# A change to a kernel

A Trainium2 kernel in raw Bass. Each change is traced through the code before it is run; then its result is given, and at the end why.

## The inputs

The reference program's inputs, by name, type and shape:

~~~text
L0_attn_x: float32 [16, 256, 128]
L0_attn_norm_w: float32 [128]
L0_attn_Win: float32 [128, 256]
L0_attn_b_in: float32 [256]
L0_attn_conv_w: float32 [256, 1, 4]
L0_attn_conv_b: float32 [256]
L0_attn_A: float32 [256, 16, 16]
L0_attn_Bm: float32 [256, 16, 1]
L0_attn_Cm: float32 [256, 1, 16]
L0_attn_Wout: float32 [256, 128]
L0_attn_b_out: float32 [128]
L0_ffn_router_w: float32 [128, 64]
L0_ffn_shared_gate_w: float32 [128, 64]
L0_ffn_shared_up_w: float32 [128, 64]
L0_ffn_shared_down_w: float32 [64, 128]
L0_ffn_expert_gate_k: float32 [64, 128, 64]
L0_ffn_expert_up_k: float32 [64, 128, 64]
L0_ffn_expert_down_k: float32 [64, 64, 128]
L1_attn_W_charge: float32 [1, 128]
L1_attn_b_charge: float32 [1]
L1_attn_W_shell: float32 [64, 128]
L1_attn_b_shell: float32 [64]
L1_attn_omega: float32 [32, 64]
L1_attn_rff_bias: float32 [32]
L1_attn_W_combine: float32 [64, 320]
L1_attn_W_v: float32 [128, 128]
L1_attn_b_v: float32 [128]
L1_attn_W_out: float32 [128, 128]
L1_attn_b_out: float32 [128]
L1_attn_log_temp: float32 []
L1_ffn_router_w: float32 [8, 128]
L1_ffn_w1: float32 [128, 1024]
L1_ffn_w2: float32 [1024, 128]
L2_attn_Wq: float32 [128, 128]
L2_attn_Wk: float32 [128, 128]
L2_attn_Wv: float32 [128, 128]
L2_attn_Wp: float32 [128, 128]
L2_attn_bp: float32 [128]
L2_attn_conv_w: float32 [128, 3]
L2_attn_conv_b: float32 [128]
L2_ffn_W1: float32 [4, 128, 512]
L2_ffn_b1: float32 [4, 512]
L2_ffn_W2: float32 [4, 512, 128]
L2_ffn_b2: float32 [4, 128]
L2_ffn_Wu: float32 [128, 1]
L2_ffn_bu: float32 [1]
L3_attn_Wk: float32 [128, 128]
L3_attn_Wv: float32 [128, 128]
L3_attn_Wr: float32 [128, 128]
L3_attn_Wo: float32 [128, 128]
L3_attn_time_decay: float32 [128]
L3_attn_time_first: float32 [128]
L3_attn_mix_k: float32 [1, 1, 128]
L3_attn_mix_v: float32 [1, 1, 128]
L3_attn_mix_r: float32 [1, 1, 128]
L3_ffn_Wg: float32 [8, 128, 128]
L3_ffn_Wu: float32 [8, 128, 128]
L3_ffn_Wd: float32 [8, 128, 128]
L3_ffn_Wr: float32 [128, 8]
L3_ffn_temperature: float32 [1]
~~~

## The kernel

This version passes the check below. Parts that the changes do not touch are left out, as marked.

~~~python
from contextlib import ExitStack
import concourse.bass as bass
from concourse import mybir
F32 = mybir.dt.float32
F32R = mybir.dt.float32r
BF16 = mybir.dt.bfloat16
ALU = mybir.AluOpType
ACT = mybir.ActivationFunctionType
AX_X = mybir.AxisListType.X
P = 128
BATCH, SEQ, D = 16, 256, 128
TOKENS = BATCH * SEQ
TILES = TOKENS // P
GROUP = 512
# ... lines 15 to 21 left out
class Chip:
# ... lines 23 to 30 left out
    def spot(self):
        return (self.nc.sbuf_base + 31) // 32 * 32
    def at(self, name, shape, dt, offset):
        return self.nc.alloc_sbuf_tensor_at(name, shape, dt, offset=offset)
# ... lines 35 to 44 left out
def share(k):
    k.x = k.sb("x", [P, TILES, D])
    k.x_at = []
    k.x_at.append(k.spot())
    k.xh = k.sb("xn_hi", [P, BATCH * PADDED], F32R)
    k.x_at.append(k.spot())
    k.xl = k.sb("xn_lo", [P, BATCH * PADDED], F32R)
# ... lines 52 to 64 left out
    k.ypsum = k.ps("ypsum")
    k.turn = k.ps("turn")
# ... lines 67 to 108 left out
def post_copy_scalar(k, act, bias):
    if bias is None:
        act.activation(k.yT[:, :], k.ypsum[:, :], ACT.Copy).then_inc(k.y_copied, 1)
    else:
        act.activation(k.yT[:, :], k.ypsum[:, :], ACT.Identity, bias=bias).then_inc(k.y_copied, 1)
def post_add_tensor(k, pe, n):
# ... lines 115 to 117 left out
    for j in range(GT):
        last = pe.transpose(k.turn[:, j * P:(j + 1) * P], k.yT[:, j * P:(j + 1) * P], k.ident[:, :])
    last.then_inc(k.y_turned, 1)
def post_add_vector(k, dve, n, g):
    x = k.x[:, bass.ds(g * GT, GT), :]
    dve.wait_ge(k.y_turned, n + 1)
    dve.tensor_tensor(x, x, k.turn[:, :].rearrange("p (j d) -> p j d", j=GT), ALU.add).then_inc(k.x_done, 1)
# ... lines 125 to 152 left out
def post_norm_gpsimd(k, pool, n):
    pool.wait_ge(k.moments_done, n + 1)
    pool.tensor_tensor(k.var[:, :], k.moments[:, :, 1], k.eps[:, 0:1].to_broadcast([P, GT]), ALU.add).then_inc(k.var_done, 1)
    pool.wait_ge(k.var_done, n + 1)
    pool.tensor_tensor(k.rstd[:, :], k.var[:, :], k.half_neg[:, 0:1].to_broadcast([P, GT]), ALU.pow)\
        .then_inc(k.rstd_done, 1)
def post_turn_tensor(k, pe, n):
    pe.wait_ge(k.xn_done, n + 1)
    for j in range(GT):
        last = pe.transpose(k.turn[:, j * P:(j + 1) * P], k.xn[:, j, :], k.ident[:, :])
    last.then_inc(k.xn_turned, 1)
def post_turn_scalar(k, act, n, g):
    act.wait_ge(k.xn_turned, n + 1)
    act.activation(lo_hi(k, g)(k.xh), k.turn[:, :].rearrange("p (b s) -> p b s", b=GB), ACT.Copy)\
        .then_inc(k.hi_done, 1)
def post_turn_vector(k, dve, n, g):
    dve.wait_ge(k.hi_done, n + 1)
    view = lo_hi(k, g)
    dve.tensor_tensor(view(k.xl), k.turn[:, :].rearrange("p (b s) -> p b s", b=GB), view(k.xh).bitcast(F32),
# ... lines 172 to 263 left out
def route_scalar(k, act, step, n, g, r):
# ... lines 265 to 270 left out
    if step == 1:
# ... lines 272 to 274 left out
        elif r.kind == "steps":
# ... lines 276 to 286 left out
def top2_vector(k, dve, link, p):
    gt, eq = (k.pair[:, i, :, :].rearrange("p j (e f) -> p j e f", e=8) for i in range(2))
    other = p.unsqueeze(2).to_broadcast([P, GT, 8, 8])
    own = p.unsqueeze(3).to_broadcast([P, GT, 8, 8])
    dve.tensor_tensor(gt, other, own, ALU.is_gt)
    link.then(dve.tensor_tensor(eq, other, own, ALU.is_equal))
    link.then(dve.tensor_tensor(eq, eq, k.lower[:, :, :].unsqueeze(1).to_broadcast([P, GT, 8, 8]), ALU.mult))
# ... lines 294 to 297 left out
def route_vector(k, dve, step, n, g, r):
# ... lines 299 to 317 left out
    def scale(out, values, total, floor, how):
        link.then(dve.tensor_scalar(k.tot[:, :], total, floor, None, how))
        link.then(dve.reciprocal(k.inv[:, :], k.tot[:, :]))
        return dve.tensor_tensor(out, values, k.inv[:, :].unsqueeze(2).to_broadcast([P, GT, e]), ALU.mult)
# ... lines 322 to 337 left out
    if r.kind == "steps":
# ... lines 339 to 347 left out
        link.then(dve.tensor_tensor(pick, k.rank[:, :, 0:4].unsqueeze(2).to_broadcast([P, GT, 4, 4]),
                                    k.turn4[:, :, :].unsqueeze(1).to_broadcast([P, GT, 4, 4]), ALU.mult))
        dve.tensor_reduce(w, pick, AX_X, ALU.add).then_inc(k.parts_done, 1)
    if r.kind == "zone":
# ... lines 352 to 361 left out
        link.then(dve.tensor_tensor(w, w, k.small[:, 2, :].unsqueeze(2).to_broadcast([P, GT, e]), ALU.mult))
# ... lines 363 to 365 left out
    assert link.n == links, (r.kind, link.n)
# ... lines 367 to 397 left out
class Moe:
    def __init__(self, name, kind, chunks, route, unit, sources, shared=None, load=None):
# ... lines 400 to 406 left out
        self.slots = 2 if load else 1
    def allocate(self, k, stack):
# ... lines 409 to 411 left out
        self.raw = k.sb(f"{self.name}_raw", [P, n, self.slots * self.step, P], F32, stack)
# ... lines 413 to 418 left out
        self.loaded = k.loads[:self.slots]
        self.before = k.load_count[:self.slots]
        self.split0 = k.split0
        for load in range(self.load_of(self.all - 1) + 1):
            k.load_count[load % self.slots] += 16 * n
    def load_of(self, c):
        return c // self.step
    def wait_load(self, eng, c):
        load = self.load_of(c)
        slot = load % self.slots
        eng.wait_ge(self.loaded[slot], self.before[slot] + 16 * len(self.sources) * (load // self.slots + 1))
# ... lines 430 to 451 left out
    def load(self, sp, lo_split, after=None):
        for at in range(0, self.all, self.step):
            load = self.load_of(at)
            slot = load % self.slots
            if load >= self.slots:
                sp.wait_ge(lo_split, self.split0 + (load - self.slots + 1) * self.step)
# ... lines 458 to 469 left out
    def pieces(self, c):
        at = c % (self.slots * self.step)
# ... lines 472 to 496 left out
def moe_stage(k, s, load_here=False, bias1=None, b2=None, last=False):
# ... lines 498 to 505 left out
    assert C % RING_A == 0
    with ExitStack() as st:
# ... lines 508 to 522 left out
        def at(g, c):
            return chunk0 + g * C + c
# ... lines 525 to 539 left out
        with nc.Block() as block:
            @block.tensor
            def _(pe):
# ... lines 543 to 561 left out
                def down(g, c):
# ... lines 563 to 567 left out
                    product = mm3(pe, k.ypsum[:, :], s.hi[:, n_down, c, :], s.lo[:, n_down, c, :], ahi[i][:, :], alo[i][:, :],
                                  start=(c == 0), stop=(c == C - 1))
                    product.then_inc(k.down_done, 1)
                    if c == 0 and b2 is not None:
                        pe.matmul(k.ypsum[:, :], b2[:, :], k.weights_t[0:s.route.e, bass.ds(g * GROUP, GROUP)],
# ... lines 573 to 631 left out
            def _(dve):
# ... lines 633 to 665 left out
                def vector_step(k, dve, step, n, g, route):
                    if not last:
                        post_vector(k, dve, step, n, g, route)
                    elif step in (2, 20):
# ... lines 670 to 694 left out
            def _(sp):
# ... lines 696 to 698 left out
                if load_here:
                    def after(load):
# ... lines 701 to 703 left out
                        elif load % 2 == 0 and 2 <= load // 2 < s.units:
# ... lines 705 to 784 left out
def load_attn(k):
# ... lines 786 to 798 left out
    with ExitStack() as early:
# ... lines 800 to 804 left out
        square = ("L1_attn_W_v", "L1_attn_W_out", "L2_attn_Wq", "L2_attn_Wk", "L2_attn_Wv", "L2_attn_Wp",
                  "L3_attn_Wk", "L3_attn_Wv", "L3_attn_Wr", "L3_attn_Wo")
        for name in square:
# ... lines 808 to 832 left out
        bank = [k.ps(f"prep{i}", stack=early) for i in range(5)]
        ev = events(k, "prep", "in tables act turned copied link pe2", early)
        first, others = loads[:len(square)], loads[len(square):]
# ... lines 836 to 956 left out
        self.g, self.first, self.last = g, first, last
# ... lines 958 to 990 left out
def attn1(k, weights):
# ... lines 992 to 995 left out
    with ExitStack() as st:
        sb = lambda name, shape, dt=F32: k.sb(f"at1_{name}", shape, dt, st)
        shell, square = sb("shell", [65, GROUP]), sb("square", [64, GROUP])
# ... lines 999 to 1007 left out
        A = [k.ps(f"at1_bank{i}", stack=st) for i in range(5)]
        route_scratch(k, "at1", st, weights.route)
        ev = events(k, "at1", "shell_psum shell_done proj_done r2_done r_done q_done ang_done phis_done phis_turned "
                    "phisT_done z_psum z_copied phi_done phi_turned phiT_done v_psum vT_done v_turned v_done "
# ... lines 1012 to 1019 left out
        with k.nc.Block() as block:
            prefetch(k, block, weights)
            @block.tensor
            def _(pe):
                def project(g):
                    view = lo_hi(k, g)
                    xh, xl = view(k.xh), view(k.xl)
                    if not isinstance(g, int) or g:
                        pe.wait_ge(ev["z_copied"], g * GT)
                        pe.wait_ge(ev["v_done"], g)
                    mm3(pe, A[0][0:65, :], a["shell_w"][1][:, :], a["shell_w"][2][:, :], xh, xl)\
                        .then_inc(ev["shell_psum"], 1)
                    mm3(pe, A[2][:, :], a["vo_w"][1][:, :], a["vo_w"][2][:, :], xh, xl).then_inc(ev["v_psum"], 1)
                def angles(g):
# ... lines 1034 to 1040 left out
                    for j in range(GT):
                        tile = slice(j * P, (j + 1) * P)
                        last = pe.matmul(A[1][:, 132 + j:133 + j], square[:, tile], a["ones"][0:64, :],
# ... lines 1044 to 1075 left out
                def turn(g):
# ... lines 1077 to 1082 left out
                def attend(g):
                    pe.wait_ge(ev["v_done"], g + 1)
                    pe.wait_ge(k.y_copied, base + g)
                    for b in range(GB):
                        pe.wait_ge(ev["pT_done"], g * GB + b + 1)
                        pe.matmul(k.ypsum[:, b * SEQ:(b + 1) * SEQ], V[:, 2 * b, :], PT[:, b, 0:256],
                                  start=True, stop=False)
                        last = pe.matmul(k.ypsum[:, b * SEQ + P:(b + 1) * SEQ], V[:, 2 * b + 1, :],
# ... lines 1091 to 1095 left out
                def body(p):
# ... lines 1097 to 1102 left out
                    p.part(2, turn)
# ... lines 1104 to 1112 left out
            def _(act):
                def shells(g):
                    act.wait_ge(ev["shell_psum"], g + 1)
                    act.activation(shell[:, :], A[0][0:65, :], ACT.Identity, bias=a["b_shell"][:, 0:1])
                    act.activation(square[:, :], A[0][0:64, :], ACT.Square, bias=a["b_shell"][0:64, 0:1])\
                       .then_inc(ev["shell_done"], 1)
                    act.wait_ge(ev["v_psum"], g + 1)
# ... lines 1120 to 1134 left out
                def values(g):
                    act.wait_ge(ev["v_turned"], g + 1)
                    act.activation(V[:, :, :], A[2][:, :].rearrange("p (j d) -> p j d", j=GT), ACT.Copy)\
                       .then_inc(ev["v_done"], 1)
# ... lines 1139 to 1174 left out
            def _(dve):
# ... lines 1176 to 1178 left out
                def angles(g):
# ... lines 1180 to 1183 left out
                    rr = r[:, :].unsqueeze(2).to_broadcast([P, GT, 32])
                    dve.tensor_tensor(ang[:, :, 0:32], proj, rr, ALU.mult)
                    link.then(dve.tensor_tensor(ang[:, :, 32:64], proj, rr, ALU.mult))
                    link.then(dve.tensor_tensor(ang[:, :, :], ang[:, :, :], a["rff"][:, :].unsqueeze(1)
                                                .to_broadcast([P, GT, 64]), ALU.add))
# ... lines 1189 to 1197 left out
                def features(g):
# ... lines 1199 to 1209 left out
                    assert link.n + 6 == FEATURE_LINKS
# ... lines 1211 to 1219 left out
                def divide(g):
# ... lines 1221 to 1227 left out
                    assert link.n + 4 == ATTEND_LINKS
# ... lines 1229 to 1242 left out
            def _(pool):
                def lengths(g):
                    pool.wait_ge(ev["r2_done"], g + 1)
                    pool.tensor_tensor(r[:, :], r2[:, :], k.half_neg[:, 0:1].to_broadcast([P, GT]), ALU.pow)\
# ... lines 1247 to 1254 left out
def attn2(k, weights):
    a = k.a
    with ExitStack() as st:
# ... lines 1258 to 1266 left out
        A = [k.ps(f"at2_bank{i}", stack=st) for i in range(5)]
        route_scratch(k, "at2", st, weights.route)
        ev = events(k, "at2", "q_psum k_psum v_psum q_low k_low q_exp k_exp q_done k_done vT_done k_turned v_turned "
# ... lines 1270 to 1272 left out
        with k.nc.Block() as block:
            prefetch(k, block, weights)
            @block.tensor
            def _(pe):
# ... lines 1277 to 1283 left out
                def convolve(g):
                    view = lo_hi(k, g)
                    pe.wait_ge(k.y_copied, base + g)
                    for j in range(3):
                        mm3(pe, k.ypsum[:, :], a[f"tap{j}"][1][:, :], a[f"tap{j}"][2][:, :], view(k.xh, j - 1),
                            view(k.xl, j - 1), start=(j == 0), stop=False)
                def turn(g):
                    for i, (name, src, done) in enumerate((("k", pos[1], "k_done"), ("v", vT, "vT_done"))):
                        pe.wait_ge(ev[done], g + 1)
# ... lines 1293 to 1314 left out
                def output(g):
                    pe.wait_ge(ev["att_done"], g + 1)
                    pe.matmul(k.ypsum[:, :], a["wp_t"][:, :], att[:, :], start=False, stop=True).then_inc(k.y_done, 1)
# ... lines 1318 to 1320 left out
                def body(p):
# ... lines 1322 to 1328 left out
                    p.part(0, turn)
# ... lines 1330 to 1334 left out
            def _(act):
                def exponentials(g):
# ... lines 1337 to 1339 left out
                    act.wait_ge(ev["v_psum"], g + 1)
# ... lines 1341 to 1358 left out
            def _(dve):
# ... lines 1360 to 1368 left out
                def state(g):
# ... lines 1370 to 1376 left out
                    dve.tensor_tensor(kv[:, :, :], A[3][:, 0:GB * D].rearrange("p (b d) -> p b d", b=GB),
                                      a["blocks"][:, :].unsqueeze(1).to_broadcast([P, GB, D]), ALU.mult)\
# ... lines 1379 to 1402 left out
def attn3(k, weights):
    a = k.a
    NONE = -1e38
    with ExitStack() as st:
# ... lines 1407 to 1413 left out
        before, after = peak[:, :, 0:SEQ], peak[:, :, 1:SEQ + 1]
        A = [k.ps(f"at3_bank{i}", stack=st) for i in range(3)]
        route_scratch(k, "at3", st, weights.route)
        ev = events(k, "at3", "k_psum v_psum r_psum args_done exps_done out_done link rneg_done v_copied "
# ... lines 1418 to 1428 left out
        with k.nc.Block() as block:
            prefetch(k, block, weights)
            @block.tensor
            def _(pe):
# ... lines 1433 to 1442 left out
                def output(g):
                    pe.wait_ge(ev["out_done"], g + 1)
                    pe.wait_ge(k.y_copied, base + g)
                    pe.matmul(k.ypsum[:, :], a["wo_t"][:, :], out[:, :], start=True, stop=True).then_inc(k.y_done, 1)
# ... lines 1447 to 1459 left out
            def _(act):
                def values(g):
                    act.wait_ge(ev["v_psum"], g + 1)
# ... lines 1463 to 1484 left out
            def _(dve):
# ... lines 1486 to 1489 left out
                def peaks(g):
                    link = Chain(dve, ev["link"], g * LINKS)
                    dve.wait_ge(ev["k_psum"], g + 1)
                    for b in range(GB):
                        last = dve.tensor_tensor_scan(peak[:, b, 1:SEQ + 1], w.to_broadcast([P, SEQ]),
# ... lines 1495 to 1519 left out
                def quotient(g):
# ... lines 1521 to 1530 left out
                    assert link.n == LINKS - 1
# ... lines 1532 to 1552 left out
                    pool.wait_ge(ev["exps_done"], g + 1)
                    pool.tensor_tensor(sv[:, :, :], s2, split(vs[:, :]), ALU.mult).then_inc(ev["sv_done"], 1)
                    link = Chain(pool, ev["pool_link"], g * 2)
                    pool.wait_ge(ev["sv_done"], g + 1)
                    link.then(pool.tensor_tensor(ov[:, :, :], e2, split(vs[:, :]), ALU.mult))
                def numerator(g):
                    link = Chain(pool, ev["pool_link"], g * 2 + 1)
                    pool.wait_ge(ev["num_done"], g + 1)
                    link.then(pool.tensor_tensor(o1[:, :, :], e1, num[:, :, 0:SEQ], ALU.mult))
                    pool.tensor_tensor(o1[:, :, :], o1[:, :, :], ov[:, :, :], ALU.add).then_inc(ev["o1_done"], 1)
                def post(g):
                    post_gpsimd(k, pool, base + g)
                def body(p):
                    p.part(0, exponent)
                    p.part(1, post)
                    p.part(0, products)
                    p.part(0, numerator)
                pipelined(pool, 1, body)
    finish_stage(k, weights.route)
CH, ST = 256, 16
CT = CH // P
PACK = P // ST
PACKS = CH // PACK
CHUNK = 32
CHUNKS = SEQ // CHUNK
QUAD = P // CHUNK
UNITS = CH // QUAD
LEVELS = 5
TRIS = (PACKS + 2) // 3
# ... lines 1582 to 1588 stand in the diff
        wout, b_out = k.sb("ssm_wout", [P, CT, D], F32, st), k.sb("ssm_b_out", [P, 1], F32, st)
        k.turned_at = k.spot()
        turned = k.sb("ssm_turned", [P, 8192], F32, st)
        with ExitStack() as early:
            s = Scan(k, early, wout, b_out, turned)
            with nc.Block() as block:
                scan_loads(k, s, block)
                scan_tensor(k, s, block)
                scan_scalar(k, s, block)
                scan_vector(k, s, block)
                scan_gpsimd(k, s, block)
                load_params(k, block, early)
                build_tables(k, block)
        project(k, s, next_route)
    finish_stage(k, next_route)
class Scan:
    def __init__(self, k, st, wout, b_out, turned):
        nc = k.nc
        self.wout, self.b_out, self.turned = wout, b_out, turned
        sb = lambda name, shape, dt=F32: k.sb(f"ssm_{name}", shape, dt, st)
        self.bias = sb("bias", [P, TAPS, CH])
        self.mask8, self.mask4 = sb("mask8", [P, PACK]), sb("mask4", [P, QUAD])
# ... lines 1611 to 1616 stand in the diff
        self.U = early[:, :].rearrange("p (c j) -> p c j", j=CHUNK)
        self.T0 = early[:, :].rearrange("p (u c j) -> p u c j", c=QUAD, j=CHUNK)
        self.G = self.mix[:, :].rearrange("p (u m) -> p u m", m=P)
        self.F = self.mix[:, :].rearrange("p (g c j) -> p g c j", c=PACK, j=CHUNK)
        self.U2 = self.turned[:, :].rearrange("p (u m) -> p u m", m=P)
        self.yc = self.turned[:, :].rearrange("p (t n) -> p t n", t=CT)
        self.win_hi, self.win_lo = (k.at(f"ssm_win_{x}", [P, TAPS, CH], F32R, k.turned_at + 4096 * i)
# ... lines 1624 to 1631 stand in the diff
        self.turn = k.turn
        self.wide = [k.ps(f"ssm_bank{i}", (P, 1024), stack=st) for i in range(3)]
        self.bank = [self.wide[i // 2][:, 512 * (i % 2):512 * (i % 2 + 1)] for i in range(6)]
# ... lines 1635 to 1641 stand in the diff
        def take(*shape):
            nonlocal at
            n = 1
            for x in shape:
                n *= x
            v = t[:, at:at + n]
            at += n
            if len(shape) == 2:
                v = v.rearrange("p (a b) -> p a b", a=shape[0])
            return v
        self.compact = take(PACKS, ST)
        self.bc = take(2, P)
        self.crep, self.ccol = take(PACKS, ST), take(PACKS)
        self.lc = self.mix[:, 0:PACKS * CHUNK].rearrange("p (g n) -> p g n", n=CHUNK)
        self.h = [take(GT, D) for _ in range(2)]
        self.stats, self.moments = take(TILES, 6), take(TILES, 2)
        self.t1, self.rstd, self.t3, self.t4, self.scale, self.gain, self.shift, self.offset = (take(TILES) for _ in range(8))
        self.one, self.minus, self.eps_rms, self.zero = take(1), take(1), take(1), take(2 * CHUNK)
        self.win, self.norm_w = take(CH), take(1)
        self.taps, self.wraw = take(CH, TAPS), take(TAPS, CH)
        self.conv_b, self.b_in, self.sums, self.diff = take(CH), take(CH), take(TAPS, CH), take(TAPS, CH)
def trio(t):
    return slice(3 * t, min(3 * t + 3, PACKS))
def slots(bank, t, first, n):
    packs = min(3, PACKS - 3 * t)
    return bank[:, 0:480].rearrange("p (i m) -> p i m", i=3)[:, 0:packs, first:first + n]
def by_place(t, g):
    each = GROUP // CHUNK
    return t[:, 0:TOKENS].rearrange("p (j q) -> p j q", q=P)[:, :, g * each:(g + 1) * each]
def from_tokens(bank):
    return bank[:, :].rearrange("p (q j) -> p j q", j=CHUNK)
def chunk_ends(t, d):
    return t[:, (CHUNK - d) * P:(CHUNK - d + 1) * P].rearrange("p (b n) -> p b n", n=CHUNKS)[:, :, 0:CHUNKS - 1]
LN_FIRST, LN_TURN, LN_REST = 19, 22, 23
def scan_loads(k, s, block):
    io, nc, ev = k.io, k.nc, s.ev
# ... lines 1678 to 1680 left out
    def _(sp):
        sp.wait_ge(ev["a_zero"], 2)
        blocks = io["L0_attn_A"].rearrange("(g c) r s -> c r g s", c=PACK)
        for c in range(PACK):
            at = slice(ST * c, ST * (c + 1))
            sp.dma_start(s.A[at, :, at], blocks[c]).then_inc(ev["a_in"], 16)
        for i, name in enumerate(("L0_attn_Bm", "L0_attn_Cm")):
            src = bass.AP(io[name].tensor, 0, [[P, PACKS], [1, P]])
            sp.dma_start(s.bc[0:PACKS, i, :], src).then_inc(ev["bc_in"], 16)
# ... lines 1690 to 1706 left out
        sp.dma_start(s.rows.rearrange("(t p) n -> p t n", p=P)[:, :, 0:CHUNK],
                     s.zero.rearrange("p (t n) -> p t n", t=2)).then_inc(ev["zero_out"], 16)
        rows = s.rows.rearrange("(g c) n -> c g n", c=PACK)[:, :, CHUNK:]
        for i in range(2):
            sp.wait_ge(ev["k_copied"], i + 1)
            sp.dma_start(rows[:, 16 * i:16 * i + 16, :], s.kernel[i].rearrange("c (g n) -> c g n", n=CHUNK))\
# ... lines 1713 to 1716 left out
        for c in range(QUAD):
            src = bass.AP(s.rows.tensor, c * 2 * CHUNK + 1, [[1, CHUNK], [QUAD * 2 * CHUNK, UNITS], [1, CHUNK]])
            sp.dma_start(s.T0c[CHUNK * c:CHUNK * (c + 1), :, :], src).then_inc(ev["t0_in"], 16)
def scan_tensor(k, s, block):
    ev, bank, A, AT = s.ev, s.bank, s.A, s.AT
    turn = [k.turn, k.ypsum]
    @block.tensor
    def _(pe):
        pe.wait_ge(k.consts_done, 5)
        pe.wait_ge(ev["bc_in"], 32)
        for i in range(2):
            last = pe.transpose(k.turn[:, i * PACKS:(i + 1) * PACKS], s.bc[0:PACKS, i, :], k.ident[0:PACKS, 0:PACKS])
        last.then_inc(ev["bc_turned"], 1)
        for q in range(8):
            if q == 0:
                pe.wait_ge(ev["a_in"], 16 * PACK)
            if q >= 4:
                pe.wait_ge(ev["at_copied"], q - 3)
            for i in range(4):
                last = pe.transpose(bank[2 + q % 4][:, i * P:(i + 1) * P], A[:, 4 * q + i, 0:P], k.ident[:, :])
            last.then_inc(ev["at_turned"], 1)
        pe.wait_ge(ev["bc_copied"], 1)
        pe.wait_ge(ev["ac_done"], 1)
        def evicted(n):
            pe.wait_ge(ev["t_copied"], n + 1)
            pe.wait_ge(ev["a_copied"], n + 1)
        def norm(g):
            pe.wait_ge(ev["h_done"], g + 1)
            if g >= 2:
                pe.wait_ge(ev["lo"], g - 1)
            for j in range(GT):
                last = pe.transpose(turn[g % 2][:, j * P:(j + 1) * P], s.h[g % 2][:, j, :], k.ident[:, :])
            last.then_inc(ev["turned"], 1)
        for n in range(ROUNDS):
            level, t = divmod(n, TRIS)
            if n >= LN_TURN and (n - LN_TURN) % 2 == 0 and (n - LN_TURN) // 2 < GROUPS:
                norm((n - LN_TURN) // 2)
            if level == 0:
                pe.wait_ge(ev["at_copied"], (min(3 * t + 3, PACKS) - 1) // 4 + 1)
                if 1 <= n < 3:
                    pe.wait_ge(ev["at_copied"], 2 * n + 4)
            else:
                evicted(n - TRIS)
            if n >= 3:
                evicted(n - 3)
            more = 1 << level
# ... lines 1763 to 1772 stand in the diff
            evicted(n)
        pe.wait_ge(ev["lo"], GROUPS)
        pe.wait_ge(ev["lc_done"], 1)
        for i, out in enumerate((k.ypsum, bank[4])):
            pe.matmul(out[0:PACK, :], s.mask8[:, :], s.lc[:, 16 * i:16 * i + 16, :].rearrange("p g n -> p (g n)"),
                      start=True, stop=True).then_inc(ev["k_psum"], 1)
        pe.wait_ge(ev["win_done"], 1)
        pe.wait_ge(ev["shifted"], 1)
        for i in range(8):
            if i >= 2:
                pe.wait_ge(ev["u_done"], i - 1)
            for at in range(4):
                j = 4 * i + 3 - at
                for m in range(TAPS):
                    if j >= m:
                        x = [t[:, (j - m) * P:(j - m + 1) * P] for t in (k.xh, k.xl)]
                    else:
                        x = [t[:, m - j - 1, :] for t in s.before]
                    last = mm3(pe, s.wide[i % 2][:, at * CH:(at + 1) * CH], *x, s.win_hi[:, m, :],
                               s.win_lo[:, m, :], start=(m == 0), stop=(m == TAPS - 1))
            last.then_inc(ev["u_psum"], 1)
            for e in (2 * i, 2 * i + 1):
                pe.wait_ge(ev["e_pool" if e % 2 else "e_dve"], e // 2 + 1)
                if e == 0:
                    pe.wait_ge(ev["k_copied"], 2)
                if e >= 2:
                    pe.wait_ge(ev["g_copied"], e - 1)
                for v in range(4):
                    last = pe.transpose(bank[4 + e % 2][:, v * P:(v + 1) * P],
                                        s.E[e % E_RING].rearrange("p g c j -> p (g c j)")[:, v * P:(v + 1) * P],
                                        k.ident[:, :])
                last.then_inc(ev["g_turned"], 1)
        def turn_u(r):
            if r >= 3:
                pe.wait_ge(ev["u2_done"], r - 2)
            if r == 2:
                pe.wait_ge(ev["g_copied"], PAIRS)
            out = (k.turn, k.ypsum, bank[5])[r % 3]
            for i in range(4):
                u = 4 * r + i
                last = pe.transpose(out[:, i * P:(i + 1) * P],
                                    s.U[:, QUAD * u:QUAD * (u + 1), :].rearrange("p c j -> p (c j)"), k.ident[:, :])
            last.then_inc(ev["ut_turned"], 1)
        def state(q):
            pe.wait_ge(ev["u2_done"], 2 * q + 2)
            pe.wait_ge(ev["g_copied"], 2 * q + 2)
            if q >= 3:
                pe.wait_ge(ev["v_done"], q - 2)
            for i in range(4):
                for half in range(2):
                    u = 2 * (4 * q + i) + half
                    last = pe.matmul(bank[q % 3][:, i * P:i * P + 112], s.G[:, u, :],
                                     s.U2[:, u, :].rearrange("p (b n) -> p b n", n=CHUNKS)[:, :, 0:CHUNKS - 1],
                                     start=(half == 0), stop=(half == 1))
            last.then_inc(ev["v_psum"], 1)
        pe.wait_ge(ev["u_done"], 8)
        for r in range(16):
            turn_u(r)
            if r >= 4 and r % 2 == 0:
# ... lines 1832 to 1852 stand in the diff
                pe.wait_ge(ev["y_done"], r - 3)
            for i in range(2):
                p = 2 * r + i
# ... lines 1856 to 1876 stand in the diff
            t, first = r // 8, r % 8 * 4
            pe.wait_ge(ev["y_done"], 8 * t + 8)
            if r >= 4:
                pe.wait_ge(ev["yc_dve" if r % 2 else "yc_act"], (r - 4) // 2 + 1)
            out = (bank[3], bank[4], bank[5], k.turn)[r % 4]
            for i in range(4):
                last = pe.transpose(out[:, i * P:(i + 1) * P], s.Y[t][:, :, first + i], k.ident[:, :])
            last.then_inc(ev["yt_turned"], 1)
def finish_y(s, eng, copy, name, parity):
    for r in range(parity, 16, 2):
        t, first = r // 8, r % 8 * 4
        eng.wait_ge(s.ev["yt_turned"], r + 1)
        out = (s.bank[3], s.bank[4], s.bank[5], s.turn)[r % 4]
        to = s.yc[:, t, :].rearrange("p (q j) -> p q j", j=CHUNK)[:, :, first:first + 4]
        copy(to, out[:, :].rearrange("p (i q) -> p q i", i=4)).then_inc(s.ev[name], 1)
def scan_scalar(k, s, block):
    ev, bank, A, AT = s.ev, s.bank, s.A, s.AT
    @block.scalar
    def _(act):
        copy = lambda out, src: act.activation(out, src, ACT.Copy)
        act.dma_start(s.compact, k.io["L0_attn_A"].rearrange("(g c) r s -> (c r) g s", c=PACK)).then_inc(ev["ac_in"], 16)
        for c in range(PACK):
            src = bass.AP(k.io["L0_attn_Cm"].tensor, ST * c, [[0, ST], [ST * PACK, PACKS], [1, ST]])
            act.dma_start(s.crep[ST * c:ST * (c + 1), :, :], src).then_inc(ev["ac_in"], 16)
        act.wait_ge(ev["bc_turned"], 1)
        copy(AT[:, :, P], k.turn[:, 0:PACKS])
        copy(s.ccol, k.turn[:, PACKS:2 * PACKS]).then_inc(ev["bc_copied"], 1)
        for q in range(8):
            act.wait_ge(ev["at_turned"], q + 1)
            copy(AT[:, 4 * q:4 * q + 4, 0:P], bank[2 + q % 4][:, :].rearrange("p (i m) -> p i m", i=4))\
                .then_inc(ev["at_copied"], 1)
        def norm(g):
            if g == 0:
                act.wait_ge(ev["scale_done"], 1)
            if g >= 2:
                act.wait_ge(ev["turned"], g - 1)
            for j in range(GT):
                at = g * GT + j
                last = act.activation(s.h[g % 2][:, j, :], k.x[:, at, :], ACT.Identity, scale=s.scale[:, at:at + 1],
                                      bias=s.offset[:, at:at + 1])
            last.then_inc(ev["h_done"], 1)
        def hi(g):
            act.wait_ge(ev["turned"], g + 1)
            copy(by_place(k.xh, g), from_tokens((k.turn, k.ypsum)[g % 2])).then_inc(ev["hi"], 1)
        for n in range(ROUNDS):
            level, t = divmod(n, TRIS)
            more = 1 << level
            if n >= LN_TURN and (n - LN_TURN) % 2 == 0 and (n - LN_TURN) // 2 < GROUPS:
# ... lines 1925 to 1932 stand in the diff
                norm(g)
        for i, out in enumerate((k.ypsum, bank[4])):
            act.wait_ge(ev["k_psum"], i + 1)
            copy(s.kernel[i], out[0:PACK, :]).then_inc(ev["k_copied"], 1)
        for e in range(PAIRS):
            act.wait_ge(ev["g_turned"], e + 1)
            copy(s.G[:, 4 * e:4 * e + 4, :], bank[4 + e % 2][:, :].rearrange("p (i m) -> p i m", i=4))\
                .then_inc(ev["g_copied"], 1)
        act.wait_ge(ev["u_done"], 8)
        for r in range(16):
# ... lines 1943 to 1954 stand in the diff
    turn = [k.turn, k.ypsum]
    @block.vector
    def _(dve):
        dve.memset(A[:, 0:16, 0:P], 0.0).then_inc(ev["a_zero"], 1)
        for t in s.before:
            dve.memset(t[:, :, 0:P:CHUNKS].bitcast(F32), 0.0)
        dve.wait_ge(k.consts_done, 5)
        dve.tensor_reduce(s.first[:, :], k.ident[:, :].rearrange("p (b n) -> p n b", n=CHUNKS), AX_X, ALU.add)\
           .then_inc(ev["first"], 1)
        dve.wait_ge(ev["ac_in"], 16 * (PACK + 1))
        dve.tensor_tensor(s.crep, s.crep, s.compact, ALU.mult).then_inc(ev["ac_mul"], 1)
        dve.wait_ge(ev["ac_mul"], 1)
        dve.tensor_reduce(A[:, :, P], s.crep, AX_X, ALU.add).then_inc(ev["ac_done"], 1)
        def stats(g):
            dve.wait_ge(k.loads[g], 16)
            for j in range(GT):
                last = dve.bn_stats(s.stats[:, g * GT + j, :], k.x[:, g * GT + j, :])
            last.then_inc(ev["stats"], 1)
        def aggregate():
            dve.wait_ge(ev["stats"], GROUPS)
            for j in range(TILES):
                last = dve.bn_aggr(s.moments[:, j, :], s.stats[:, j, :])
            last.then_inc(ev["aggr"], 1)
        def rest(g):
            dve.wait_ge(ev["hi"], g + 1)
            dve.tensor_tensor(by_place(k.xl, g), from_tokens(turn[g % 2]), by_place(k.xh, g).bitcast(F32), ALU.subtract)\
               .then_inc(ev["lo"], 1)
        def weights():
            dve.wait_ge(ev["par_in"], s.par_total)
# ... lines 1984 to 1990 left out
        def shifted():
            dve.wait_ge(ev["lo"], GROUPS)
            for t, x in zip(s.before, (k.xh, k.xl)):
                for d in range(1, TAPS):
                    last = dve.tensor_copy(t[:, d - 1, :].rearrange("p (b n) -> p b n", n=CHUNKS)[:, :, 1:],
                                           chunk_ends(x, d))
            last.then_inc(ev["shifted"], 1)
        for n in range(ROUNDS):
            level, t = divmod(n, TRIS)
            more = 1 << level
            dve.wait_ge(ev["squared"], n + 1)
            b1 = bank[2 * (n % 3) + 1]
            dve.tensor_copy(A[:, trio(t), P + more:P + 2 * more], slots(b1, t, P, more))
            dve.tensor_copy(A[:, trio(t), 0:P], slots(b1, t, 0, P)).then_inc(ev["a_copied"], 1)
            if n < GROUPS:
                stats(n)
            if n == GROUPS:
                aggregate()
            if n == GROUPS + 2:
                weights()
            g, odd = divmod(n - LN_REST, 2)
            if 0 <= g < GROUPS and not odd:
                rest(g)
        shifted()
        def expand(e):
            if e >= E_RING:
                dve.wait_ge(ev["g_turned"], e - E_RING + 1)
            expanded(s, dve, e).then_inc(ev["e_dve"], 1)
        dve.wait_ge(ev["t_copied"], ROUNDS)
        dve.wait_ge(ev["masks"], 1)
        dve.wait_ge(ev["bc_copied"], 1)
        dve.tensor_tensor(s.lc, AT[:, :, P:P + CHUNK], s.ccol.unsqueeze(2).to_broadcast([P, PACKS, CHUNK]), ALU.mult)\
           .then_inc(ev["lc_done"], 1)
        dve.wait_ge(ev["bias_done"], 1)
        dve.wait_ge(ev["zero_out"], 16)
        expand(0)
        expand(2)
        for i in range(8):
            dve.wait_ge(ev["u_psum"], i + 1)
            bias = s.bias[:, 0:1, :].to_broadcast([P, TAPS, CH]) if i else s.bias[:, :, :]
            dve.tensor_tensor(s.U[:, :, CHUNK - 4 - 4 * i:CHUNK - 4 * i],
                              s.wide[i % 2][:, :].rearrange("p (j c) -> p c j", j=4), bias.rearrange("p j c -> p c j"),
                              ALU.add).then_inc(ev["u_done"], 1)
# ... lines 2034 to 2041 stand in the diff
            for i in range(4):
# ... lines 2043 to 2063 stand in the diff
            dve.tensor_tensor(y, y, (bank[0], bank[1], bank[2], k.ypsum)[r % 4][:, :], ALU.add).then_inc(ev["y_done"], 1)
        finish_y(s, dve, dve.tensor_copy, "yc_dve", 1)
def expanded(s, eng, e):
    return eng.tensor_tensor(s.E[e % E_RING],
                             s.AT[:, 2 * e:2 * e + 2, P:P + CHUNK].unsqueeze(2).to_broadcast([P, 2, PACK, CHUNK]),
                             s.mask8[:, :].unsqueeze(1).unsqueeze(3).to_broadcast([P, 2, PACK, CHUNK]), ALU.mult)
def scan_gpsimd(k, s, block):
    ev, A = s.ev, s.A
    @block.gpsimd
    def _(pool):
        pool.memset(A[:, 16:PACKS, 0:P], 0.0).then_inc(ev["a_zero"], 1)
        link = Chain(pool, ev["pool"], 0)
        for tile, pattern, size in ((s.mask8[:, :], [[ST, PACK]], ST), (s.mask4[:, :], [[CHUNK, QUAD]], CHUNK)):
            link.then(pool.memset(tile, 1.0))
            link.then(pool.affine_select(out=tile, in_=tile, fill=0.0, compare_op=ALU.is_ge, base=0,
                                         pattern=[[-step, n] for step, n in pattern], channel_multiplier=1))
            link.then(pool.affine_select(out=tile, in_=tile, fill=0.0, compare_op=ALU.is_ge, base=size - 1,
                                         pattern=pattern, channel_multiplier=-1))
        pool.memset(s.zero, 0.0).then_inc(ev["k_zero"], 1)
        pool.memset(s.eps_rms, 1e-6)
        pool.memset(s.minus, -1.0)
        link.then(pool.memset(s.one, 1.0))
        pool.memset(k.tick2[:, :], 0.0).then_inc(ev["masks"], 1)
        pool.wait_ge(ev["aggr"], 1)
        wide = lambda t: t.to_broadcast([P, TILES])
        mean, var = s.moments[:, :, 0], s.moments[:, :, 1]
        link.then(pool.tensor_tensor(s.t1, var, wide(k.eps[:, 0:1]), ALU.add))
        link.then(pool.tensor_tensor(s.rstd, s.t1, wide(k.half_neg[:, 0:1]), ALU.pow))
        link.then(pool.tensor_tensor(s.t3, var, s.rstd, ALU.mult))
        link.then(pool.tensor_tensor(s.t3, s.t3, s.rstd, ALU.mult))
# ... lines 2094 to 2109 left out
        all4 = lambda t: t.unsqueeze(1).to_broadcast([P, TAPS, CH])
# ... lines 2111 to 2119 left out
        for e in range(1, PAIRS, 2):
            if e >= E_RING:
                pool.wait_ge(ev["g_turned"], e - E_RING + 1)
            expanded(s, pool, e).then_inc(ev["e_pool"], 1)
        pool.wait_ge(ev["t0_in"], 64)
        pool.wait_ge(ev["ut_turned"], 16)
        for r in range(16):
            pool.tensor_tensor(s.T0[:, 4 * r:4 * r + 4, :, :],
                               s.T0c[:, 4 * r:4 * r + 4, :].unsqueeze(2).to_broadcast([P, 4, QUAD, CHUNK]),
                               s.mask4[:, :].unsqueeze(1).unsqueeze(3).to_broadcast([P, 4, QUAD, CHUNK]), ALU.mult)\
                .then_inc(ev["t0_done"], 1)
def project(k, s, next_route):
    nc = k.nc
    base = k.turn0
    with ExitStack() as st:
        route_scratch(k, "proj", st, next_route)
        turns = range(GROUPS + 2)
        with nc.Block() as block:
            @block.tensor
            def _(pe):
                def output(g):
                    if g:
                        pe.wait_ge(k.y_copied, base + g)
                    for t in range(CT):
                        last = pe.matmul(k.ypsum[:, :], s.wout[:, t, :], s.yc[:, t, g * GROUP:(g + 1) * GROUP],
# ... lines 2145 to 2170 left out
            def _(dve):
                for t in (k.xh, k.xl):
                    v = t[:, 0:BATCH * PADDED].rearrange("p (b s) -> p b s", b=BATCH)
# ... lines 2174 to 2211 left out
def kernel(**inputs):
# ... lines 2213 to 2225 left out
    return r.results[0]["out"].reshape(BATCH, SEQ, D)
~~~

## The check

Each version is built for the chip and then run in the instruction-level simulator with its race detector on. The run must end, and the outputs must be finite and agree with the reference within bounds. A version can fail by a data race, a semaphore race, a deadlock, NaN or inf, wrong values, a read of memory that it has not written, or a refusal by the build. The simulator fills memory that was never written with NaN and refuses most reads of bytes that still belong to an earlier tile.

## Change 1, to the kernel above

~~~diff
--- before.py
+++ after.py
@@ -1582,7 +1582,6 @@
 ROUNDS = LEVELS * TRIS
 PAIRS = PACKS // 2
 E_RING = 12
-SUBS = 4
 def ssm(k, next_route):
     nc = k.nc
     with ExitStack() as st:
@@ -1611,6 +1610,7 @@
         self.first = sb("first", [P, CHUNKS])
         self.before = [sb(f"before_{x}", [P, TAPS - 1, P], F32R) for x in ("hi", "lo")]
         self.A = sb("A", [P, PACKS, P + CHUNK])
+        at_spot = k.spot()
         self.AT = sb("AT", [P, PACKS, P + CHUNK])
         early, self.mix = sb("early", [P, 8192]), sb("mix", [P, 8192])
         self.carve(early)
@@ -1624,8 +1624,10 @@
                                     for i, x in enumerate(("hi", "lo")))
         self.E = [self.turned[:, 2048 + 512 * i:2560 + 512 * i].rearrange("p (g c j) -> p g c j", g=2, c=PACK)
                   for i in range(E_RING)]
-        self.H = self.AT[:, :, :].rearrange("p g m -> p (g m)")[:, 0:PACKS * P].rearrange("p (g m) -> p g m", m=P)
-        self.Y = [k.at(f"ssm_Y{i}", [P, P, CHUNK], F32, k.x_at[i]) for i in range(2)]
+        self.A64, self.AT64 = (self.mix[:, 4096 * i:4096 * (i + 1)].rearrange("p (g m) -> p g m", m=P) for i in range(2))
+        self.A128 = self.AT[:, :, 0:P]
+        self.H = k.at("ssm_H", [P, PACKS, P], F32, k.x_at[0])
+        self.Y = [k.at(f"ssm_Y{i}", [P, P, CHUNK], F32, (k.x_at[1], at_spot)[i]) for i in range(2)]
         self.T0c = k.at("ssm_toeplitz", [P, UNITS, CHUNK], F32, k.x_at[1])
         self.kernel = [k.xn[0:PACK, :, :].rearrange("p a d -> p (a d)"), k.yT[0:PACK, :]]
         self.rows = nc.dram_tensor("scratch_kernels", (CH, 2 * CHUNK), F32, kind="Internal").ap()
@@ -1635,7 +1637,8 @@
         self.ev = events(k, "ssm", "a_in a_zero ac_in ac_mul ac_done lc_done bc_in par_in masks bc_turned bc_copied at_turned at_copied squared "
                          "t_copied a_copied k_psum k_copied k_zero zero_out k_out "
                          "shifted stats aggr pool scale_done h_done turned hi lo win_link win_done first bias_done u_psum u_done "
-                         "e_dve e_pool g_turned g_copied ut_turned u2_done v_psum v_done h_zero sc_psum sc_done f_done "
+                         "e_dve e_pool g_turned g_copied ut_turned u2_done v_psum v_done h_zero sq_psum at64_done a64_done a128_psum a128_done "
+                         "step1_psum step1_done step2_psum step2_done step4_psum step4_done f_done "
                          "t0_in t0_done near_psum y_near y_psum y_done yt_turned yc_act yc_dve", st)
     def carve(self, t):
         at = 0
@@ -1763,10 +1766,7 @@
             b0, b1 = bank[2 * (n % 3)], bank[2 * (n % 3) + 1]
             for i, p in enumerate(range(PACKS)[trio(t)]):
                 at = 160 * i
-                if level < LEVELS - 1:
-                    pe.matmul(b0[:, at:at + P + more], A[:, p, 0:P], AT[:, p, 0:P + more], start=True, stop=True)
-                else:
-                    pe.matmul(b0[:, at + P:at + P + more], A[:, p, 0:P], AT[:, p, P:P + more], start=True, stop=True)
+                pe.matmul(b0[:, at:at + P + more], A[:, p, 0:P], AT[:, p, 0:P + more], start=True, stop=True)
                 last = pe.matmul(b1[:, at:at + P + more], AT[:, p, 0:P], A[:, p, 0:P + more], start=True, stop=True)
             last.then_inc(ev["squared"], 1)
         for n in range(ROUNDS - 3, ROUNDS):
@@ -1832,21 +1832,67 @@
                 state((r - 4) // 2)
         for q in range(6, 8):
             state(q)
-        pe.wait_ge(ev["v_done"], 8)
-        pe.wait_ge(ev["u2_done"], 16)
+        nbank = (bank[5], k.turn, k.ypsum)
         ybank = (bank[0], bank[1], bank[2], k.ypsum)
+        def square(q):
+            if q == 0:
+                pe.wait_ge(ev["u2_done"], 16)
+                pe.wait_ge(ev["g_copied"], PAIRS)
+            if q >= 2:
+                pe.wait_ge(ev["at64_done"], q - 1)
+                pe.wait_ge(ev["a64_done"], q - 1)
+            out = ((bank[3], bank[4]), (bank[5], k.turn))[q % 2]
+            for i in range(4):
+                p = 4 * q + i
+                pe.matmul(out[0][:, i * P:(i + 1) * P], A[:, p, 0:P], AT[:, p, 0:P], start=True, stop=True)
+                last = pe.matmul(out[1][:, i * P:(i + 1) * P], AT[:, p, 0:P], A[:, p, 0:P], start=True, stop=True)
+            last.then_inc(ev["sq_psum"], 1)
+        def square_again(q):
+            if q == 0:
+                pe.wait_ge(ev["at64_done"], 8)
+                pe.wait_ge(ev["a64_done"], 8)
+            if q >= 2:
+                pe.wait_ge(ev["a128_done"], q - 1)
+            for i in range(4):
+                p = 4 * q + i
+                last = pe.matmul(bank[3 + q % 2][:, i * P:(i + 1) * P], s.AT64[:, p, :], s.A64[:, p, :],
+                                 start=True, stop=True)
+            last.then_inc(ev["a128_psum"], 1)
+        def carried(q, d):
+            power, psum, done = {1: (A, "step1_psum", "step1_done"), 2: (s.A64, "step2_psum", "step2_done"),
+                                 4: (s.A128, "step4_psum", "step4_done")}[d]
+            if d == 1:
+                pe.wait_ge(ev["v_done"], q + 1)
+                if q == 0:
+                    pe.wait_ge(ev["h_zero"], 1)
+                    pe.wait_ge(ev["v_done"], 8)
+            if d == 2:
+                pe.wait_ge(ev["step1_done"], q + 1)
+            if d == 4:
+                pe.wait_ge(ev["step2_done"], q + 1)
+                pe.wait_ge(ev["a128_done"], q + 1)
+            if q >= 3:
+                pe.wait_ge(ev[done], q - 2)
+            elif d > 1:
+                pe.wait_ge(ev["step1_done" if d == 2 else "step2_done"], 8)
+            n = CHUNKS - 1 - d
+            for i in range(4):
+                p = 4 * q + i
+                last = pe.matmul(bank[q % 3][:, i * BATCH * n:(i + 1) * BATCH * n], power[:, p, 0:P],
+                                 s.H[:, p, :].rearrange("p (b n) -> p b n", n=CHUNKS)[:, :, 1:1 + n],
+                                 start=True, stop=True)
+            last.then_inc(ev[psum], 1)
         def near(r):
             pe.wait_ge(ev["t0_done"], r + 1)
-            if r >= 4:
-                pe.wait_ge(ev["y_near"], r - 3)
+            if r >= 3:
+                pe.wait_ge(ev["y_near"], r - 2)
             for u in range(4):
-                last = pe.matmul(ybank[r % 4][:, u * P:(u + 1) * P], s.U2[:, 4 * r + u, :],
+                last = pe.matmul(nbank[r % 3][:, u * P:(u + 1) * P], s.U2[:, 4 * r + u, :],
                                  s.T0[:, 4 * r + u, :, :].rearrange("p c j -> p (c j)"), start=True, stop=True)
             last.then_inc(ev["near_psum"], 1)
         def far(r):
             if r == 0:
-                pe.wait_ge(ev["h_zero"], 1)
-                pe.wait_ge(ev["sc_done"], SUBS * (CHUNKS - 2))
+                pe.wait_ge(ev["step4_done"], 8)
                 pe.wait_ge(ev["y_near"], 16)
             pe.wait_ge(ev["f_done"], r + 1)
             if r >= 4:
@@ -1856,21 +1902,18 @@
                 last = pe.matmul(ybank[r % 4][:, i * 2 * P:(i + 1) * 2 * P], s.H[:, p, :],
                                  s.F[:, p, :, :].rearrange("p c j -> p (c j)"), start=True, stop=True)
             last.then_inc(ev["y_psum"], 1)
-        done = 0
-        for n in range(1, CHUNKS - 1):
-            for sub in range(SUBS):
-                if n > 1:
-                    pe.wait_ge(ev["sc_done"], SUBS * (n - 2) + sub + 1)
-                out = (bank[3], bank[4], bank[5], k.turn)[sub]
-                for i in range(8):
-                    p = 8 * sub + i
-                    last = pe.matmul(out[:, i * BATCH:(i + 1) * BATCH], A[:, p, 0:P], s.H[:, p, n:P:CHUNKS],
-                                     start=True, stop=True)
-                last.then_inc(ev["sc_psum"], 1)
-                if (SUBS * (n - 1) + sub) * 16 // 24 >= done:
-                    near(done)
-                    done += 1
-        assert done == 16
+        for q in range(8):
+            square(q)
+        for q in range(8):
+            carried(q, 1)
+            square_again(q)
+        for q in range(8):
+            carried(q, 2)
+            near(q)
+        for q in range(8):
+            carried(q, 4)
+        for q in range(8, 16):
+            near(q)
         for r in range(16):
             far(r)
         for r in range(16):
@@ -1925,8 +1968,7 @@
                 hi((n - LN_TURN) // 2)
             act.wait_ge(ev["squared"], n + 1)
             b0 = bank[2 * (n % 3)]
-            if level < LEVELS - 1:
-                copy(AT[:, trio(t), 0:P], slots(b0, t, 0, P))
+            copy(AT[:, trio(t), 0:P], slots(b0, t, 0, P))
             copy(AT[:, trio(t), P + more:P + 2 * more], slots(b0, t, P, more)).then_inc(ev["t_copied"], 1)
             g, odd = divmod(n - LN_FIRST, 2)
             if 0 <= g < GROUPS and not odd:
@@ -1943,12 +1985,22 @@
             act.wait_ge(ev["ut_turned"], r + 1)
             copy(s.U2[:, 4 * r:4 * r + 4, :], (k.turn, k.ypsum, bank[5])[r % 3][:, :].rearrange("p (i m) -> p i m", i=4))\
                 .then_inc(ev["u2_done"], 1)
+        for q in range(8):
+            act.wait_ge(ev["sq_psum"], q + 1)
+            copy(s.AT64[:, 4 * q:4 * q + 4, :], (bank[3], bank[5])[q % 2][:, :].rearrange("p (i m) -> p i m", i=4))\
+                .then_inc(ev["at64_done"], 1)
+        for q in range(8):
+            act.wait_ge(ev["a128_psum"], q + 1)
+            copy(s.A128[:, 4 * q:4 * q + 4, :], bank[3 + q % 2][:, :].rearrange("p (i m) -> p i m", i=4))\
+                .then_inc(ev["a128_done"], 1)
         for r in range(16):
             act.wait_ge(ev["near_psum"], r + 1)
+            if r == 0:
+                act.wait_ge(ev["t0_done"], 16)
             if r == 8:
-                act.wait_ge(ev["t0_done"], 16)
+                act.wait_ge(ev["step4_psum"], 8)
             copy(s.Y[r // 8][:, r % 8 * 16:r % 8 * 16 + 16, :].rearrange("p c j -> p (c j)"),
-                 (bank[0], bank[1], bank[2], k.ypsum)[r % 4][:, :]).then_inc(ev["y_near"], 1)
+                 (bank[5], k.turn, k.ypsum)[r % 3][:, :]).then_inc(ev["y_near"], 1)
         finish_y(s, act, copy, "yc_act", 0)
 def scan_vector(k, s, block):
     ev, bank, A, AT = s.ev, s.bank, s.A, s.AT
@@ -2034,8 +2086,6 @@
             for e in (4 * i + 4, 4 * i + 6):
                 if e < PAIRS:
                     expand(e)
-        dve.wait_ge(ev["e_pool"], PAIRS // 2)
-        dve.wait_ge(ev["e_dve"], PAIRS // 2)
         dve.memset(s.H[:, :, 0:P:CHUNKS], 0.0).then_inc(ev["h_zero"], 1)
         for q in range(8):
             dve.wait_ge(ev["v_psum"], q + 1)
@@ -2043,21 +2093,33 @@
                 last = dve.tensor_copy(s.H[:, 4 * q + i, :].rearrange("p (b n) -> p b n", n=CHUNKS)[:, :, 1:],
                                        bank[q % 3][:, i * P:i * P + 112].rearrange("p (b n) -> p b n", b=BATCH))
             last.then_inc(ev["v_done"], 1)
-        f = 0
+        for q in range(8):
+            dve.wait_ge(ev["sq_psum"], q + 1)
+            dve.tensor_copy(s.A64[:, 4 * q:4 * q + 4, :], (bank[4], k.turn)[q % 2][:, :].rearrange("p (i m) -> p i m", i=4))\
+               .then_inc(ev["a64_done"], 1)
+        def carried(q, d, psum, done):
+            n = CHUNKS - 1 - d
+            dve.wait_ge(ev[psum], q + 1)
+            h = s.H[:, 4 * q:4 * q + 4, :].rearrange("p g (b n) -> p g b n", n=CHUNKS)[:, :, :, 1 + d:]
+            v = bank[q % 3][:, 0:4 * BATCH * n].rearrange("p (g b n) -> p g b n", g=4, b=BATCH)
+            dve.tensor_tensor(h, h, v, ALU.add).then_inc(ev[done], 1)
+        def reach(f):
+            dve.tensor_tensor(s.F[:, 2 * f:2 * f + 2, :, :],
+                              A[:, 2 * f:2 * f + 2, P:P + CHUNK].unsqueeze(2).to_broadcast([P, 2, PACK, CHUNK]),
+                              s.mask8[:, :].unsqueeze(1).unsqueeze(3).to_broadcast([P, 2, PACK, CHUNK]), ALU.mult)\
+               .then_inc(ev["f_done"], 1)
         dve.wait_ge(ev["v_done"], 8)
-        for n in range(1, CHUNKS - 1):
-            for sub in range(SUBS):
-                dve.wait_ge(ev["sc_psum"], SUBS * (n - 1) + sub + 1)
-                out = (bank[3], bank[4], bank[5], k.turn)[sub]
-                h = s.H[:, 8 * sub:8 * sub + 8, n + 1:P:CHUNKS]
-                dve.tensor_tensor(h, h, out[:, 0:8 * BATCH].rearrange("p (g b) -> p g b", b=BATCH), ALU.add)\
-                   .then_inc(ev["sc_done"], 1)
-                if f < PAIRS:
-                    dve.tensor_tensor(s.F[:, 2 * f:2 * f + 2, :, :],
-                                      A[:, 2 * f:2 * f + 2, P:P + CHUNK].unsqueeze(2).to_broadcast([P, 2, PACK, CHUNK]),
-                                      s.mask8[:, :].unsqueeze(1).unsqueeze(3).to_broadcast([P, 2, PACK, CHUNK]), ALU.mult)\
-                       .then_inc(ev["f_done"], 1)
-                    f += 1
+        for q in range(8):
+            carried(q, 1, "step1_psum", "step1_done")
+        dve.wait_ge(ev["step1_done"], 8)
+        for q in range(8):
+            carried(q, 2, "step2_psum", "step2_done")
+        dve.wait_ge(ev["step2_done"], 8)
+        dve.wait_ge(ev["a128_done"], 8)
+        for q in range(8):
+            carried(q, 4, "step4_psum", "step4_done")
+            reach(2 * q)
+            reach(2 * q + 1)
         for r in range(16):
             dve.wait_ge(ev["y_psum"], r + 1)
             y = s.Y[r // 8][:, r % 8 * 16:r % 8 * 16 + 16, :].rearrange("p c j -> p (c j)")
~~~

### Trace

1. The hunks in order.
 - `SUBS` is removed.
 - `at_spot = k.spot()` is taken before `AT`.
 - New views are `A64` and `AT64` (halves of `mix`) and `A128` (`AT[:, :, 0:P]`). `H` moves to `x_at[0]` (over `xh`), `Y[0]` to `x_at[1]` (over `xl` and `T0c`), and `Y[1]` to `at_spot` (over `AT`).
 - Events `sc_*` give way to `sq_psum`, `at64_done`, `a64_done`, `a128_*` and `step1/2/4_*`.
 - The last level now squares the transpose as well.
 - PE gains `square`, `square_again` and `carried`; `near` uses three banks, and the 24-trip chain goes.
 - ACT copies `AT` at every level, then AT64, A128 and the near results.
 - DVE loses two waits, and gains A64 copies, three add passes and `reach`.

2. Arithmetic. Is the new scan the old recurrence? The old loop did H[n+1] += A^T H[n] for n = 1..6, column 0 being zero. The new one has `n = CHUNKS - 1 - d`: d=1 reads columns 1..6 and writes 2..7; d=2 reads 1..5, writes 3..7; d=4 reads 1..3, writes 5..7. With powers M, M^2 and M^4 this is a doubling prefix scan over columns 1..7, and it gives the same sums.

3. Powers. A matmul gives lhsT.T @ rhs (the Trainium skill, TensorE page). Five levels leave A^32 in A. `out[0]` = A.T·AT is (A^64)^T, copied to `AT64` by ACT; `out[1]` = AT.T·A is A^64, copied to `A64` by DVE. `square_again` gives AT64.T·A64 = A^128. All three serve as lhsT in the same orientation as the old `A[:, p, 0:P]`. `square` needs AT at power 32, and the removed `if level < LEVELS - 1` now lets PE and ACT produce it. Width at level 4 is 128+16 = 144 per 160 slot, 464 at most for three. Orientation and level agree.

4. H over `xh`: does the DVE memset hit `xh` while PE reads it? The removed e_pool/e_dve waits protected AT, where H no longer lies. The u loop on DVE ends at `u_psum` 8, PE's last read of xh. `shifted` and `rest` are DVE's own earlier reads, long before and linked through `shifted` and `u_psum`. Column 0 is memset and 1..7 copied, so all 4096 words are written before `far`. The region holds BATCH*PADDED words; PADDED is not printed, but the old `Y[0]` was the same 4096 words there.

5. `Y[0]` over `T0c`. Question: can ACT overwrite T0c before Pool has read it? The wait `t0_done` 16 moved from r==8 to r==0, ahead of the first write. Pool needs only `t0_in` 64 and `ut_turned` 16, both earlier, so that wait can finish. PE's last read of xl is covered by `u_done` 8 on ACT.

6. `Y[1]` over AT: 16,384 bytes inside 20,480. After the `ROUNDS` loop, the readers of AT are lc, `expanded`, `square` and step 4. At r==8 ACT waits `step4_psum` 8, the last A128 read. Pool's expansions reach PE through `e_pool`, all 8 of which PE met before `turn_u`; DVE's likewise through `e_dve`. lc feeds the earlier k matmuls. Closed without the deleted DVE waits.

7. A128 written into AT columns 0:128 by ACT: each copy follows `a128_psum`, which PE raises after all eight squares have read AT. The TensorE page of the Trainium skill states that matmuls complete in program order. Columns 128:160 are untouched.

8. `mix`. G is read by `state`. The first A64/AT64 write waits `sq_psum` 1, later on PE than state(7); `square(0)` also waits `g_copied` 16, ordering ACT's G writes before DVE's. Then `reach(0)` writes F words 0..511, over A64 packs 0..3. Does PE still read A64? DVE has waited `step4_psum` 1, issued after every `carried(q, 2)` and `square_again`; PE order closes it. reach(15) ends at word 8192, over AT64, by then unread. Sixteen `f_done` increments match far's r+1.

9. Banks for the squares. q=0 uses 3,4; q=1 uses 5 and turn. q=0 waits `u2_done` 16 (bank 5, turn, ypsum) and `g_copied` 16 (banks 4,5); bank 3 is cleared by `u_done` 8. q=2 waits both counts at 1, q=7 both at 6, each being the copy of q-2. `square_again(0)` waits both at 8; q=2 waits `a128_done` 1 for bank 3.

10. Banks 0..2 in `carried`. d=1, q=0 waits `h_zero` and `v_done` 8; q=3 waits `step1_done` 1; q=7 waits 5. d=2, q=0..2 waits `step1_done` 8, then q>=3 counts step2. d=4 does likewise with step2 at 8. Widest use is 4·16·6 = 384 columns. RAW of H on PE is the q+1 wait; WAR is `psum` before the DVE add. On DVE the adds are separated by `v_done` 8, `step1_done` 8 and `step2_done` 8, so the same-engine read-after-write hazard that the VectorE page of the Trainium skill warns of is covered.

11. `near`: bank 5, turn, ypsum. near(0) follows `at64_done`/`a64_done` 8 and `u2_done` 16. r=3 waits `y_near` 1, r=15 waits 13. ACT reads by the same r%3 list. `far(0)` waits `step4_done` 8 (banks 0..2) and `y_near` 16 (ypsum, and the Y contents DVE adds to). Final transposes use 3,4 (after `a128_done` 8 in carried(7,4)) and 5, turn (after `y_near` 16).

12. Deadlock walk. PE: squares, [carried 1, square_again], [carried 2, near 0..7], carried 4, near 8..15, far. DVE: v copies, A64, step1, step2, wait a128 8, step4 with reach, y. ACT: AT64, A128, near copies. carried(3,1) needs step1_done 1, and DVE reaches it after A64 copies, whose `sq_psum` are all earlier on PE. A128 copies need only square_again. near(7) needs y_near 5, free before r==8. near(11) needs y_near 9, and ACT's r==8 needs `step4_psum` 8, already behind PE. No cycle.

13. Operands. The adds use `[P,4,16,n]` with one PSUM input, three free dims as `expanded` has; output is 4-byte SBUF. Moving operands are strided SBUF fp32 with at most 96 columns. Events grow by 9 to 66 in this set; the concurrent total cannot be formed from printed lines. No SBUF is added.

14. Weighing. No fault was found. The riskiest accesses are `Y[1]` over AT, closed by `act.wait_ge(ev["step4_psum"], 8)`, and F over A64, closed by DVE's step4 wait. Residual risk lies in unprinted users of the `xh` region and in numerical bounds. The forecast is a pass.

Verdict before the run: it passes the check (chance of passing: 88 in 100).

### Result

The version passed the check. It also gave the right result on a Trainium2 chip.

## Why change 1 passed

A near version deadlocked:

~~~text
DeadlockException: Deadlock detected!
simulate(): machine quiescent with 45 timeline(s) still parked — deadlock:
  core 0 I-1704: parked on SemWait { wait: SyncWait { sync_type: semaphore, id: 218, ant_name: Some("ssm_y_near"), wait_mode: sem_ge_imm, wait_value: Some(9), wait_reg: None }, receive_overhead_ns: 29 }
  core 0 I-2284: parked on SemWait { wait: SyncWait { sync_type: semaphore, id: 212, ant_name: Some("ssm_step4_psum"), wait_mode: sem_ge_imm, wait_value: Some(8), wait_reg: None }, receive_overhead_ns: 8 }
[cut]
~~~

From that version to this one:

~~~diff
--- before.py
+++ after.py
@@ -1913,5 +1913,6 @@
         for q in range(8):
             carried(q, 4)
-            near(8 + q)
+        for q in range(8, 16):
+            near(q)
         for r in range(16):
             far(r)
~~~

The new schedule could most easily have broken between PE and ACT. ACT may not write `Y[1]`, which lies over `AT`, until the step-4 matmuls have read `A128`, so at r == 8 it runs `act.wait_ge(ev["step4_psum"], 8)`. Until that passes, `y_near` stops at 8. On PE, `near(r)` waits `pe.wait_ge(ev["y_near"], r - 2)`, so `near(11)` needs 9.

The near version ran `near(8 + q)` inside the `carried(q, 4)` loop. `near(8)`, `near(9)` and `near(10)` need 6, 7 and 8 and pass. `near(11)` came after `carried(3, 4)`, when `step4_psum` could be only 4. PE waited for `y_near` 9, ACT for `step4_psum` 8, and neither could move. The message prints both waits with those values; that they sit on PE and ACT is likely, read from the code, since it names no engine.

In this version all eight `carried(q, 4)` calls are issued before `for q in range(8, 16):` reaches `near(q)`. Their own waits need only a128, step-2 and step-4 results, none of which depends on `near(8)` or a later `near`. So `step4_psum` reaches 8 and ACT goes on. The rule comes from the code: an in-order queue must not wait for a result that needs its own later instructions. The message confirms it.

The trace in hindsight. Step 12 decided it: "near(11) needs y_near 9, and ACT's r==8 needs `step4_psum` 8, already behind PE" is the very pair on which the near version hung, though step 14 names the `AT` and A64 overlays as riskiest rather than this order.

Step 13 is false in "Moving operands are strided SBUF fp32 with at most 96 columns": 96 holds for `carried(q, 1)`, but the new `square` moves `AT[:, p, 0:P]`, which is 128 columns.

The pass settles step 14's open doubts for the check: users of the `xh` region that are not printed, and the numerical bounds. Step 4 leaned on the unprinted `PADDED`, and step 13 left the concurrent semaphore total open; the build accepted it. The correct result on the chip is a separate, reported fact.

To carry over. When a buffer overlay makes one engine wait for a whole series of matmuls, and PE interleaves that series with work that needs this engine's results, count both semaphores at the first trip past the wait, and check that PE issues the whole series first.
